# A change to a kernel

A Trainium2 kernel in raw Bass. Each change is traced through the code before it is run; then its result is given, and at the end why.

## The inputs

From the reference program:

~~~python
kernel_name = 'mk_macaron_d2_jaxref_r8_6a3c23'
~~~

The reference program's inputs, by name, type and shape:

~~~text
L0_attn_hidden_states: float32 [1, 1024, 512]
L0_attn_Wq: float32 [512, 4096]
L0_attn_bq: float32 [4096]
L0_attn_Wk: float32 [512, 4096]
L0_attn_bk: float32 [4096]
L0_attn_Wv: float32 [512, 4096]
L0_attn_bv: float32 [4096]
L0_attn_Wo: float32 [4096, 512]
L0_attn_bo: float32 [512]
L0_attn_gq: float32 [4096]
L0_attn_gk: float32 [4096]
L0_ffn_w12: float32 [1024, 512]
L0_ffn_b12: float32 [1024]
L0_ffn_w3: float32 [512, 512]
L0_ffn_b3: float32 [512]
L1_attn_Wq: float32 [4096, 512]
L1_attn_bq: float32 [4096]
L1_attn_Wk: float32 [1024, 512]
L1_attn_bk: float32 [1024]
L1_attn_Wv: float32 [1024, 512]
L1_attn_bv: float32 [1024]
L1_attn_Wo: float32 [512, 4096]
L1_attn_M: float32 [8, 128, 128]
L1_attn_z: float32 [8, 128]
L1_ffn_w_gate: float32 [1376, 512]
L1_ffn_w_up: float32 [1376, 512]
L1_ffn_w_down: float32 [512, 1376]
~~~

## The kernel

This version passes the check below. Parts that the changes do not touch are left out, as marked.

~~~python
from contextlib import ExitStack
import concourse.bass as bass
from concourse import mybir
F32 = mybir.dt.float32
F32R = mybir.dt.float32r
ALU = mybir.AluOpType
ACT = mybir.ActivationFunctionType
AX = mybir.AxisListType
P = 128
TOK = 1024
DM = 512
NT = TOK // P
KB = DM // P
HALF = 512
NH = TOK // HALF
# ... lines 16 to 20 left out
HEADS = 32
HD = 128
INNER = HEADS * HD
GROUP = HALF // HD
NGROUPS = HEADS // GROUP
# ... lines 26 to 31 left out
KVH = 8
# ... lines 33 to 36 left out
LINE = 32
def whole(n):
    return (n + LINE - 1) // LINE * LINE
def wait(eng, sem, value):
    if isinstance(value, int) and value <= 0:
        return
    eng.wait_ge(sem, value)
class Core:
    def __init__(self, nc, ctx):
# ... lines 46 to 48 left out
        self.cols_in = ctx.enter_context(nc.semaphore("cols_in"))
        self.x = ctx.enter_context(nc.sbuf_tensor("x", [P, NT, DM], F32))
        self.ident = ctx.enter_context(nc.sbuf_tensor("ident", [P, P], F32))
        self.ln = LayerNormBuffers(nc, ctx)
        self.half = self.ln.small[:, 5 * NT:5 * NT + 1]
        self.first = Chunk(nc, ctx, "first")
        self.second_raw = ctx.enter_context(nc.sbuf_tensor("second_raw", [P, CHUNK], F32))
        self.ps = [ctx.enter_context(nc.psum_tensor(f"ps{i}", [P, 2 * HALF], F32)) for i in range(4)]
# ... lines 57 to 64 stand in the diff
        s = self.sem_ctx.enter_context(self.nc.semaphore(name))
        self.sems.append(s)
        return s
    def open_block(self, ctx):
        nc = self.nc
# ... lines 70 to 77 left out
        block = ctx.enter_context(nc.Block())
        @block.gpsimd
        def _(pool):
            for a, b in zip(starts, ends):
                nc.gpsimd.sem_clear(range(a, b))
        return block
    def bank(self, b):
        return self.ps[b // 2][:, (b % 2) * HALF:(b % 2 + 1) * HALF]
class Chunk:
    def __init__(self, nc, ctx, name, n=CHUNK, raw=None):
        self.raw = raw or ctx.enter_context(nc.sbuf_tensor(f"{name}_raw", [P, n], F32))
        self.hi = ctx.enter_context(nc.sbuf_tensor(f"{name}_hi", [P, n], F32R))
        self.lo = ctx.enter_context(nc.sbuf_tensor(f"{name}_lo", [P, n], F32R))
    def parts(self, c, n=P):
        return self.hi[:, c:c + n], self.lo[:, c:c + n]
class Prefetch:
    def __init__(self, core, ctx, tag, following):
        self.nc, self.first, self.second_raw = core.nc, core.first, core.second_raw
        self.src, self.second = following[0], following[1] if len(following) > 1 else None
        self.n = self.src.shape[-1]
        self.s_second = core.semaphore(f"{tag}_second_in")
        self.s_in, self.s_hi, self.s_lo = (core.semaphore(f"{tag}_first_{n}") for n in ("in", "hi", "lo"))
    def load(self, sp):
        sp.dma_start(self.first.raw[:, :self.n], self.src).then_inc(self.s_in, 16)
        if self.second is not None:
            sp.dma_start(self.second_raw[:, :self.n], self.second).then_inc(self.s_second, 16)
            sp.wait_ge(self.s_second, 16)
# ... lines 105 to 108 left out
    def low(self, eng, engine):
        eng.wait_ge(self.s_hi, 1)
        engine.tensor_tensor(self.first.lo[:, :self.n], self.first.raw[:, :self.n],
                                     self.first.hi[:, :self.n], ALU.subtract).then_inc(self.s_lo, 1)
class LayerNormBuffers:
    def __init__(self, nc, ctx):
        def sb(name, shape, dt=F32):
            return ctx.enter_context(nc.sbuf_tensor(f"ln_{name}", shape, dt))
# ... lines 117 to 121 left out
        self.hi = sb("xT_hi", [P, KB, TOK], F32R)
        self.lo = sb("xT_lo", [P, KB, TOK], F32R)
class LayerNorm:
    STEPS = NT + 3
    def __init__(self, core, ctx, tag, banks, prefetch, ahead, ahead_at=NT):
        self.ahead_at = ahead_at
        self.prefetch, self.first_products = prefetch, ahead(core)
        self.core, self.nc, self.banks, b = core, core.nc, banks, core.ln
        self.stats, self.meanvar, self.var, self.sd, self.r0, self.corr, self.rstd, self.xn, self.hi, self.lo = (
            b.stats, b.meanvar, b.var, b.sd, b.r0, b.corr, b.rstd, b.xn, b.hi, b.lo)
        def sem(name):
            return core.semaphore(f"{tag}_ln_{name}")
# ... lines 134 to 153 left out
    def normalise(self, v, k):
        nc = self.nc
        t = k - 2
        if 0 <= t < NT:
            v.wait_ge(self.s_rstd, t + 1)
            wait(v, self.s_T, t - 1)
            nc.vector.tensor_scalar(self.xn[:, t % 2, :], self.core.x[:, t, :], self.meanvar[:, t, 0:1],
                                    self.rstd[:, t:t + 1], ALU.subtract, ALU.mult).then_inc(self.s_xn, 1)
        for t in [k - 3] if k < NT else {NT + 1: [NT - 3], NT + 2: [NT - 2, NT - 1]}.get(k, []):
            if t >= 0:
                v.wait_ge(self.s_hi, t + 1)
                nc.vector.tensor_tensor(self.lo[:, :, t * P:(t + 1) * P], self._psum(t),
                                        self.hi[:, :, t * P:(t + 1) * P], ALU.subtract).then_inc(self.s_lo, 1)
# ... lines 167 to 175 left out
    def newton(self, pool, k):
        nc = self.nc
        t = k - 1
        if 0 <= t < NT:
            c = slice(t, t + 1)
            pool.wait_ge(self.s_r0, t + 1)
            nc.gpsimd.tensor_tensor(self.corr[:, c], self.var[:, c], self.r0[:, c], ALU.mult).then_inc(self.s_corr, 1)
# ... lines 183 to 248 left out
def setup_block(core, ins, following, ahead):
    nc = core.nc
    with ExitStack() as ctx:
# ... lines 252 to 254 left out
        ln = LayerNorm(core, ctx, "setup", (6, 7), prefetch, ahead)
        block = core.open_block(ctx)
        @block.sync
        def _(sp):
            for t in range(NT):
                sp.dma_start(core.x[:, t, :], ins["x"][t * P:(t + 1) * P, :]).then_inc(loaded[t], 16)
# ... lines 261 to 291 left out
def ffn0_block(core, ins, tag, following, ahead):
    nc = core.nc
    x, xT = core.x, core.ln
    with ExitStack() as ctx:
        def sb(name, shape, dt=F32):
            return ctx.enter_context(nc.sbuf_tensor(f"{tag}_{name}", shape, dt))
        def sem(name):
            return core.semaphore(f"{tag}_{name}")
        prefetch = Prefetch(core, ctx, tag, following)
        ln = LayerNorm(core, ctx, tag, (6, 7), prefetch, ahead)
# ... lines 302 to 322 left out
        def _(sp):
            sp.dma_start(b12, ins["b12T"]).then_inc(bias_in, 16)
            sp.dma_start(b3[:], ins["b3"].partition_broadcast(P)).then_inc(b3_in, 16)
            for b in range(2, MB0):
                wait(sp, w_lo_done, b - 2)
                sp.dma_start(w[b % 2].raw[:], ins["w12"][b]).then_inc(w_in[b % 2], 16)
                if b == 2:
                    sp.dma_start(w3[:], ins["w3T"]).then_inc(w3_in, 16)
# ... lines 331 to 334 left out
        def _(pool):
            pool.wait_ge(b3_in, 16)
            nc.gpsimd.tensor_tensor(b3[:], b3[:], core.half.broadcast_to([P, DM]), ALU.mult).then_inc(biased, 1)
            pool.wait_ge(biased, 1)
            for u, (mb, th) in enumerate(units):
                nc.gpsimd.tensor_tensor(x[:, u, :], x[:, u, :], b3[:], ALU.add).then_inc(biased, 1)
# ... lines 341 to 350 left out
        def _(v):
            for u, (mb, th) in enumerate(units):
                x1, x2 = core.bank(2 * (u % 2)), core.bank(2 * (u % 2) + 1)
                if th == 0 and mb + 1 < MB0:
                    v.wait_ge(w_hi_done, mb + 1)
                    nxt = w[(mb + 1) % 2]
                    nc.vector.tensor_tensor(nxt.lo[:], nxt.raw[:], nxt.hi[:], ALU.subtract).then_inc(w_lo_done, 1)
# ... lines 358 to 370 left out
            for k in range(ln.STEPS):
                ln.vector_first(v, k)
                if k < NT:
                    v.wait_ge(down_done, k + 1)
                    v.wait_ge(biased, k + 2)
                    nc.vector.scalar_tensor_tensor(out=x[:, k, :], in0=core.bank(4 + k % 2), scalar=0.5,
                                                   in1=x[:, k, :], op0=ALU.mult, op1=ALU.add).then_inc(added, 1)
# ... lines 378 to 380 left out
        def _(act):
            def w_split(b):
                wait(act, w_in[b % 2], 16 * (b // 2))
                wait(act, up_done, NH * (b - 1) - 1)
                nc.scalar.activation(w[b % 2].hi[:], w[b % 2].raw[:], ACT.Copy).then_inc(w_hi_done, 1)
            def split(u):
                mb, th = units[u]
                act.wait_ge(h_done, u + 1)
                nc.scalar.activation(h_hi[:, mb, tok(th)], h[:, u % 2, :], ACT.Copy).then_inc(h_hi_done, 1)
            for u, (mb, th) in enumerate(units):
# ... lines 391 to 398 left out
                nc.scalar.activation(sig[:, u % 2, :], core.bank(2 * (u % 2)), ACT.Sigmoid,
                                     bias=b12[:, mb:mb + 1]).then_inc(sig_done, 1)
                if th == 0:
                    act.wait_ge(w3_in, 16)
                    nc.scalar.activation(w3_hi[:, mb, :], w3[:, mb, :], ACT.Copy).then_inc(w3_hi_done, 1)
# ... lines 404 to 409 left out
        def _(pe):
# ... lines 411 to 428 left out
            for k in range(ln.STEPS):
                if k < NT:
                    pe.wait_ge(h_lo_done, NH * (MB0 - 1) + k * P // HALF + 1)
# ... lines 432 to 434 left out
def qkv_block(core, ins, scratch):
    nc = core.nc
    with ExitStack() as ctx:
        def sb(name, shape, dt=F32):
            return ctx.enter_context(nc.sbuf_tensor(f"qkv_{name}", shape, dt))
        def sem(name):
            return core.semaphore(f"qkv_{name}")
        Q, K, V = range(3)
        UNITS = 8
        xT = core.ln
        w = [sb(f"w{t}", [P, KB, HALF]) for t in range(3)]
# ... lines 446 to 463 stand in the diff
        k_in, q_in, bo_in, bv_in = sem("k_in"), sem("q_in"), sem("bo_in"), sem("bv_in")
        kn_done, k0_hi_done = sem("kn_done"), sem("k0_hi_done")
# ... lines 466 to 472 stand in the diff
                body(g)
            body(NGROUPS - 1)
        def is_last(g):
            return isinstance(g, int) and g == NGROUPS - 1
        @block.sync
        def _(sp):
            def load(g, t):
                wait(sp, w_hi_done, (g - 1) * 3 + t + 1)
                wait(sp, w_lo_done, (g - 1) * 3 + t + 1)
                sp.dma_start(w[t][:], weights[t][bass.ds(g, 1)].rearrange("a p k n -> p (a k) n"))\
                    .then_inc(w_in[t], 16)
            load(0, Q)
            sp.dma_start(bo[:], ins["bo"].partition_broadcast(P)).then_inc(bo_in, 16)
# ... lines 486 to 518 stand in the diff
                act.wait_ge(w_in[t], (g + 1) * 16)
                wait(act, proj_done, (n - 2) * UNITS - 1)
                nc.scalar.activation(w_hi[t][:], w[t][:], ACT.Copy).then_inc(w_hi_done, 1)
            split(0, Q, 0)
            def body(g):
                for t in (Q, K, V):
                    n = g * 3 + t
                    if t < V:
                        split(n + 1, t + 1, g)
                    elif not is_last(g):
                        split(n + 1, Q, g + 1)
                    for u in range(UNITS):
                        if t == V:
# ... lines 532 to 537 stand in the diff
            act.wait_ge(ms_done, 1)
            nc.scalar.activation(sd, ms, ACT.Sqrt).then_inc(sd_done, 1)
            act.wait_ge(kn_done, 1)
            nc.scalar.activation(core.first.hi[:], core.kn[:], ACT.Copy).then_inc(k0_hi_done, 1)
        @block.vector
        def _(v):
            def split(n, t):
                v.wait_ge(w_hi_done, n + 1)
                nc.vector.tensor_tensor(w_lo[t][:], w[t][:], w_hi[t][:], ALU.subtract).then_inc(w_lo_done, 1)
            def factors():
                v.wait_ge(sums_done, 1)
                nc.vector.tensor_scalar(ms, core.bank(6)[:, 0:2 * NT].rearrange("p (a t) -> p a t", a=2),
                                        1.0 / INNER, RMS_EPS, ALU.mult, ALU.add).then_inc(ms_done, 1)
# ... lines 551 to 553 left out
                nc.vector.tensor_tensor(corr, ms, r0, ALU.mult).then_inc(rs_done, 1)
                v.wait_ge(rs_done, 2)
                nc.vector.tensor_tensor(corr, corr, r0, ALU.mult).then_inc(rs_done, 1)
                v.wait_ge(rs_done, 3)
                nc.vector.tensor_scalar(corr, corr, -0.5, 1.5, ALU.mult, ALU.add).then_inc(rs_done, 1)
                v.wait_ge(rs_done, 4)
                nc.vector.tensor_tensor(rs, r0, corr, ALU.mult).then_inc(rs_done, 1)
                v.wait_ge(rs_done, 5)
                nc.vector.tensor_scalar(core.rms[:, TOK:TOK + NT], rs[:, 0, :], float(HD) ** -0.5, None,
                                        ALU.mult).then_inc(rms_done, 1)
                nc.vector.tensor_tensor(diag[:], core.ident[:].unsqueeze(1).broadcast_to([P, NT, P]),
                                        rs[:, 1, :].unsqueeze(2).broadcast_to([P, NT, P]), ALU.mult)\
# ... lines 566 to 572 stand in the diff
                    if t < V or not is_last(g):
# ... lines 574 to 588 stand in the diff
                            v.wait_ge(spread_done, 1)
# ... lines 590 to 598 stand in the diff
            nc.gpsimd.memset(ones[:], 1.0)
            for t in (Q, K):
                nc.gpsimd.memset(acc[t][:], 0.0).then_inc(acc_done, 1)
            pool.wait_ge(acc_done, 2)
            pool.wait_ge(bo_in, 16)
            for t in range(NT):
                nc.gpsimd.tensor_tensor(core.x[:, t, :], core.x[:, t, :], bo[:], ALU.add)
            def body(g):
                for t in (Q, K):
                    for u in range(UNITS):
                        m = g * 16 + t * UNITS + u
                        pool.wait_ge(sq_done, m + 1)
                        pool.wait_ge(acc_done, m + 2)
                        part = acc[t][:, (u % 2) * HALF:(u % 2 + 1) * HALF]
                        nc.gpsimd.tensor_tensor(part, part, sq[:, u % 2, :], ALU.add).then_inc(acc_done, 1)
# ... lines 614 to 617 left out
        def _(pe):
            def sums():
                pe.wait_ge(acc_done, 2 + NGROUPS * 16)
# ... lines 621 to 625 left out
            def spread():
                pe.wait_ge(diag_done, 1)
                for th in range(NH):
                    last = nc.tensor.matmul(core.bank(4 + th), ones[:], diag[:, 4 * th:4 * th + 4, :],
                                            start=True, stop=True)
                last.then_inc(spread_done, 1)
            def body(g):
                for t in (Q, K, V):
                    n = g * 3 + t
                    start = isinstance(g, int) and g == 0 and t == Q
                    if not start:
                        pe.wait_ge(w_lo_done, n + 1)
                    for u in range(UNITS):
                        if start and u == FIRST * NH:
                            pe.wait_ge(w_lo_done, 1)
                        if start and u in (0, NH):
                            continue
                        wait(pe, res_done, n * UNITS + u - 3)
                        if t == V:
                            s = slice(u * P, (u + 1) * P)
                            pairs = [((xT.hi[:, k, s], xT.lo[:, k, s]), (w_hi[t][:, k, :], w_lo[t][:, k, :]))
                                     for k in range(KB)]
                        else:
                            c = slice(u // 2 * HD, (u // 2 + 1) * HD)
                            s = slice((u % 2) * HALF, (u % 2 + 1) * HALF)
                            pairs = [((w_hi[t][:, k, c], w_lo[t][:, k, c]) if not start or u >= FIRST * NH
                                      else core.first.parts((k * FIRST + u // NH) * HD),
                                      (xT.hi[:, k, s], xT.lo[:, k, s])) for k in range(KB)]
                        product(nc, core.bank(u % 4), pairs).then_inc(proj_done, 2 if start and u == NH - 1 else 1)
                        if is_last(g) and t == V and u == AT_SUMS:
                            sums()
                        if is_last(g) and t == V and u == AT_SPREAD:
                            spread()
            groups(pe, body)
def attention_block(core, ins, scratch, following, ahead):
    nc = core.nc
    x = core.x
    T_LAG, PV_LAG, OUT_LAG, WO_LAG = 2, 6, 10, 12
    BODY = 2 * NT
    STEPS = HEADS * NT
    with ExitStack() as ctx:
        def sb(name, shape, dt=F32):
            return ctx.enter_context(nc.sbuf_tensor(f"at_{name}", shape, dt))
        def sem(name):
# ... lines 670 to 680 stand in the diff
        probs = [sb(f"probs{i}", [P, TOK]) for i in range(4)]
# ... lines 682 to 691 stand in the diff
        s_pv, s_y_hi, s_y_lo = sem("pv_done"), sem("y_hi_done"), sem("y_lo_done")
        s_wo, s_added = sem("wo_done"), sem("added")
        prefetch = Prefetch(core, ctx, "at", following)
# ... lines 695 to 701 stand in the diff
        def steps(eng, step):
            for l in range(BODY):
                step(0, l)
            with eng.Fori(1, STEPS // BODY - 1) as i:
                for l in range(BODY):
# ... lines 707 to 715 left out
        def final(i, l):
            k = BODY * i + l - WO_LAG - (HEADS - 1) * NT if isinstance(i, int) else -1
# ... lines 718 to 720 left out
            return (BODY // 4 * i + (l - lag) // 4), (m // 4) % 2, m // NT, m % 4
        def next_head(i, l):
            h = 2 * i + l // NT + 1
            return h, (l // NT + 1) % 2, not isinstance(h, int) or h < HEADS
        @block.sync
# ... lines 726 to 759 stand in the diff
                    v_part(h, hp)
                if l == 0 and isinstance(i, int) and i == 0:
                    v_part(0, 0)
                if l % NT == 5 and exists(i, l):
                    hh, par = 2 * i + l // NT, l // NT
                    part_lo(o2[par][1][:], o_raw[:], o2[par][0][:], o_lo, hh + 1, o_hi)
# ... lines 766 to 773 left out
        def _(act):
            def k_split(h, hp):
                wait(act, kn_done, h)
                wait(act, s_scores, (h - 1) * NT)
                nc.scalar.activation(k2[hp][0], kn[:], ACT.Copy).then_inc(k_hi, 1)
# ... lines 779 to 785 stand in the diff
                if l % 4 == OUT_LAG % 4 and exists(i, l, OUT_LAG):
                    J, jp, _, _ = lagging(i, l, OUT_LAG)
                    act.wait_ge(s_pv, J + 1)
                    wait(act, s_wo, 4 * (J - 1))
                    nc.scalar.activation(y2[jp][0][:], core.bank(PV_BANK), ACT.Copy).then_inc(s_y_hi, 1)
                if exists(i, l, T_LAG):
                    q = p - T_LAG
                    J, jp, _, w = lagging(i, l, T_LAG)
                    for b in range(2):
# ... lines 795 to 797 left out
                        nc.scalar.activation(
                            pT2[jp][0][:, 4 * b:4 * b + 4, w * P:(w + 1) * P],
                            T_BANKS[:, b * HALF:(b + 1) * HALF].rearrange("p (k n) -> p k n", k=4),
                            ACT.Copy).then_inc(s_pT_hi, 1)
                if exists(i, l):
                    act.wait_ge(s_bias, p + 1)
                    wait(act, s_T, 2 * (p - 4) + 2)
                    nc.scalar.activation(probs[l % 4][:], scores(l)[:], ACT.Exp, bias=nbias[:, l % 4:l % 4 + 1],
                                         scale=rq[:, l % NT:l % NT + 1], accum_out=sums[:, l % 4:l % 4 + 1])\
                        .then_inc(s_exp, 1)
                h, hp, there = next_head(i, l)
                if l % NT == 1 and there:
                    k_split(h, hp)
                if l % NT == 7 and there:
                    v_part(h, hp)
                if l == 0 and isinstance(i, int) and i == 0:
                    v_part(0, 0)
                if l % NT == 5 and exists(i, l):
                    hh, par = 2 * i + l // NT, l // NT
                    act.wait_ge(o_in, (hh + 1) * 16)
                    wait(act, s_wo, (hh - 1) * NT)
                    nc.scalar.activation(o2[par][0][:], o_raw[:], ACT.Copy).then_inc(o_hi, 1)
                if last_heads(i) and l == 12:
                    prefetch.high(act)
                if final(i, l) is not None:
                    ln.scalar(act, final(i, l))
            steps(act, step)
            for k in range(NT, ln.STEPS):
# ... lines 826 to 847 stand in the diff
                    J, jp, _, _ = lagging(i, l, OUT_LAG)
                    v.wait_ge(s_y_hi, J + 1)
                    nc.vector.tensor_tensor(y2[jp][1][:], core.bank(PV_BANK), y2[jp][0][:], ALU.subtract)\
                        .then_inc(s_y_lo, 1)
                if exists(i, l):
                    v.wait_ge(s_scores, p + 1)
                    nc.vector.reduce_max(maxes[:, l % 4:l % 4 + 1], scores(l)[:], AX.X).then_inc(s_max, 1)
                    v.wait_ge(s_max, p + 1)
                    nc.vector.tensor_scalar(nbias[:, l % 4:l % 4 + 1], maxes[:, l % 4:l % 4 + 1],
                                            rq[:, l % NT:l % NT + 1], -1.0, ALU.mult, ALU.mult).then_inc(s_bias, 1)
                if exists(i, l, T_LAG):
                    q = p - T_LAG
                    _, jp, _, w = lagging(i, l, T_LAG)
                    for b in range(2):
                        v.wait_ge(s_pT_hi, 2 * q + b + 1)
                        out = (slice(None), slice(4 * b, 4 * b + 4), slice(w * P, (w + 1) * P))
                        nc.vector.tensor_tensor(
                            pT2[jp][1][out], T_BANKS[:, b * HALF:(b + 1) * HALF].rearrange("p (k n) -> p k n", k=4),
                            pT2[jp][0][out], ALU.subtract).then_inc(s_pT_lo, 1)
# ... lines 867 to 869 left out
                if exists(i, l, WO_LAG):
# ... lines 871 to 875 left out
                    v.wait_ge(s_rsum, p - WO_LAG + 1)
                    wait(v, s_added, p - WO_LAG)
                    nc.vector.scalar_tensor_tensor(out=x[:, tile, :], in0=core.bank(WO_BANK), scalar=rsums[:, c:c + 1],
                                                   in1=x[:, tile, :], op0=ALU.mult, op1=ALU.add)\
                        .then_inc(s_added, 1)
# ... lines 881 to 893 stand in the diff
                ln.vector(v, k)
        @block.tensor
        def _(pe):
            def step(i, l):
                p = BODY * i + l
                if exists(i, l):
                    qt, hp = l % NT, l // NT
                    (qh, ql), (kh, kl) = q2[hp], k2[hp]
                    if isinstance(i, int) and 2 * i + hp == 0:
                        kh, kl = core.first.hi, core.first.lo
                    elif qt == 0:
# ... lines 905 to 912 stand in the diff
                        m = slice(n * HALF, (n + 1) * HALF)
                        last = product(nc, scores(l)[:, m], [((qh[:, s], ql[:, s]), (kh[:, m], kl[:, m]))])
                    last.then_inc(s_scores, 1)
                if exists(i, l, T_LAG):
# ... lines 917 to 924 left out
                if exists(i, l, WO_LAG):
                    J, jp, hp, w = lagging(i, l, WO_LAG)
                    if w == 0:
                        pe.wait_ge(s_y_lo, J + 1)
                        if jp == 0:
                            pe.wait_ge(o_lo, 2 * i + (l - WO_LAG) // NT + 1)
                    wait(pe, s_added, p - WO_LAG)
                    s = slice(w * P, (w + 1) * P)
                    product(nc, core.bank(WO_BANK), [((y2[jp][0][:, s], y2[jp][1][:, s]),
                                                      (o2[hp][0][:], o2[hp][1][:]))]).then_inc(s_wo, 1)
                if exists(i, l, PV_LAG):
                    J, jp, hp, c = lagging(i, l, PV_LAG)
                    if c == 0:
                        pe.wait_ge(s_pT_lo, 8 * J + 8)
                        wait(pe, s_y_lo, J)
                        if jp == 0:
                            pe.wait_ge(v_lo, 2 * i + (l - PV_LAG) // NT + 1)
# ... lines 942 to 956 left out
class Truncation:
    def __init__(self, core, ctx, tag):
        self.nc = nc = core.nc
        def sb(name):
            return ctx.enter_context(nc.sbuf_tensor(f"{tag}_{name}", [P, 2, HALF], F32))
        def sem(name):
            return core.semaphore(f"{tag}_{name}")
# ... lines 964 to 972 left out
    def magnitude(self, act, n, scale=1.0):
# ... lines 974 to 993 left out
    def signed(self, engine, eng, n, out):
# ... lines 995 to 997 left out
        engine.tensor_tensor(out, self.near[:, s, :], self.sign[:, s, :], ALU.mult).then_inc(self.s_out, 1)
def ffn1_block(core, ins, tag, following=None, ahead=None, out=None):
    nc = core.nc
    x, xT = core.x, core.ln
    with ExitStack() as ctx:
        def sb(name, shape, dt=F32):
            return ctx.enter_context(nc.sbuf_tensor(f"{tag}_{name}", shape, dt))
        def sem(name):
            return core.semaphore(f"{tag}_{name}")
        prefetch = Prefetch(core, ctx, tag, following) if out is None else None
        ln = LayerNorm(core, ctx, tag, (4, 5), prefetch, ahead, NT - 1) if out is None else None
# ... lines 1009 to 1022 left out
        down_done, added, stored = sem("down_done"), sem("added"), sem("stored")
# ... lines 1024 to 1030 left out
        def _(sp):
            for b in range(IB):
                if b >= 2:
                    wait(sp, w_lo_done, b - 2)
                    sp.dma_start(w[b % 2].raw[:], ins["wgu"][b]).then_inc(w_in[b % 2], 16)
                wait(sp, wd_lo_done, b - 1)
                sp.dma_start(wd[b % 2][:], ins["wdT"][b]).then_inc(wd_in[b % 2], 16)
# ... lines 1038 to 1041 left out
            else:
                for t in range(NT):
                    sp.wait_ge(added, t + 1)
                    sp.dma_start(out[t * P:(t + 1) * P, :], x[:, t, :]).then_inc(stored, 16)
                sp.wait_ge(stored, 16 * NT)
# ... lines 1047 to 1068 left out
        def _(act):
            def w_split(b):
                wait(act, w_in[b % 2], 16 * (b // 2))
                wait(act, up_done, NH * (b - 1) - 1)
                nc.scalar.activation(w[b % 2].hi[:], w[b % 2].raw[:], ACT.Copy).then_inc(w_hi_done, 1)
            for n in range(UP_UNITS + 1):
                if n < UP_UNITS:
                    b, th = n // NH, n % NH
                    if th == 0:
# ... lines 1078 to 1080 left out
                        nc.scalar.activation(wd_hi[:, b, :], wd[b % 2][:], ACT.Copy).then_inc(wd_hi_done, 1)
# ... lines 1082 to 1097 left out
        def _(v):
# ... lines 1099 to 1102 left out
            for n in range(UP_UNITS + 1):
                if n < UP_UNITS:
# ... lines 1105 to 1108 left out
                    nc.vector.scalar_tensor_tensor(out=silu[:, n % 2, :], in0=up_bank(n, 0),
                                                   scalar=1.0 / QSCALE, in1=sig[:, n % 2, :],
                                                   op0=ALU.mult, op1=ALU.mult).then_inc(silu_done, 1)
                    v.wait_ge(silu_done, n + 1)
                    wait(v, tr.s_sign, n - 1)
                    nc.vector.tensor_tensor(tr.clipped[:, n % 2, :], up_bank(n, 1),
                                            silu[:, n % 2, :], ALU.mult).then_inc(prod_done, 1)
# ... lines 1116 to 1119 left out
            def add(t):
                v.wait_ge(tr.s_out, UP_UNITS + t + 1)
                nc.vector.scalar_tensor_tensor(out=x[:, t, :], in0=q8[:, t % 2, :], scalar=0.5, in1=x[:, t, :],
                                               op0=ALU.mult, op1=ALU.add).then_inc(added, 1)
# ... lines 1124 to 1143 left out
        def _(pe):
# ... lines 1145 to 1163 left out
            for k in range(NT + AFTER):
                if k < NT:
                    wait(pe, tr.s_clip, UP_UNITS + k - 1)
                    pe.wait_ge(tr.s_out, NH * (IB - 1) + k * P // HALF + 1)
# ... lines 1168 to 1170 left out
def retrieval_block(core, ins, following, ahead):
    nc = core.nc
    x, xT = core.x, core.ln
    with ExitStack() as ctx:
        def sb(name, shape, dt=F32):
            return ctx.enter_context(nc.sbuf_tensor(f"rt_{name}", shape, dt))
        def sem(name):
            return core.semaphore(f"rt_{name}")
        prefetch = Prefetch(core, ctx, "rt", following)
        ln = LayerNorm(core, ctx, "rt", (6, 7), prefetch, ahead)
# ... lines 1181 to 1184 left out
        bq = sb("bq", [P, LINE])
# ... lines 1186 to 1205 left out
        UNITS = KVH * NH
# ... lines 1207 to 1214 left out
        def _(sp):
            sp.dma_start(bq[:, 0:KVH], ins["bq1T"]).then_inc(bq_in, 16)
            for h in range(KVH):
# ... lines 1218 to 1221 left out
                if h + 2 < KVH:
                    wait(sp, w_lo_done, h)
                    sp.dma_start(raws[h % 2][:, :HEADW], ins["heads"][h + 2]).then_inc(w_in[h % 2], 16)
# ... lines 1225 to 1228 left out
        def _(pool):
# ... lines 1230 to 1235 left out
            for n in range(UNITS):
# ... lines 1237 to 1242 left out
                nc.gpsimd.tensor_tensor(two[:, 0, :], two[:, 0, :], two[:, 1, :], ALU.add).then_inc(wo_pairs, 1)
# ... lines 1244 to 1249 left out
        def _(act):
# ... lines 1251 to 1257 left out
            for n in range(UNITS + LAG + 1):
# ... lines 1259 to 1270 left out
                if n < UNITS:
                    act.wait_ge(sig_done, n + 1)
                    wait(act, nd_done, n - 1)
                    nc.scalar.activation(sig_hi[:, n % 2, :], sig[:, n % 2, :], ACT.Copy).then_inc(sig_hi_done, 1)
                if n % NH == 1 and n > 1:
                    act.wait_ge(wo_summed, n // NH)
                    nc.scalar.activation(wo_hi[:, n // NH - 1, :], wo_sum(n // NH - 1), ACT.Copy).then_inc(wo_hi_done, 1)
# ... lines 1278 to 1283 left out
        def _(v):
            v.wait_ge(bq_in, 16)
            for n in range(UNITS + LAG + 1):
                h, th = n // NH, n % NH
                if n < UNITS:
                    wait(v, q_done, n)
                    wait(v, sig_lo_done, n - 1)
                    nc.vector.tensor_scalar(sig[:, n % 2, :], core.bank(n % 2), bq[:, h:h + 1], 0.0,
                                            ALU.add, ALU.min).then_inc(neg_done, 1)
# ... lines 1293 to 1312 left out
                if m >= 0:
                    v.wait_ge(ret_hi_done, m + 1)
                    nc.vector.tensor_tensor(ret_lo[:, m // NH, tok(m)], core.bank(6 + m % 2),
                                            ret_hi[:, m // NH, tok(m)], ALU.subtract).then_inc(ret_lo_done, 1)
# ... lines 1317 to 1320 left out
                if th == 0 and 1 <= h <= KVH:
                    v.wait_ge(wo_pairs, NH * h)
                    nc.vector.tensor_tensor(wo_sum(h - 1), wo[2 * (h - 1) % WO_RING][:, 0, :], wo_sum(h - 1),
                                            ALU.add).then_inc(wo_summed, 1)
# ... lines 1325 to 1333 left out
        def _(pe):
# ... lines 1335 to 1369 left out
            pe.wait_ge(er_done, UNITS)
            project(0, ready)
            num_den(UNITS - 2)
            back(UNITS - 3)
            project(1, ready)
            num_den(UNITS - 1)
            back(UNITS - 2)
            pe.wait_ge(wo_lo_done, KVH)
            for k in range(ln.STEPS):
                if k < NT:
                    pe.wait_ge(ret_lo_done, UNITS - NH + k * P // HALF + 1)
                    wait(pe, added, k - 1)
                    project(k, rest if k < 2 else ready + rest).then_inc(y_done, 1)
                if k == 0:
# ... lines 1384 to 1390 stand in the diff
    with ExitStack() as ctx:
        core = Core(nc, ctx)
        wq_first = ins["Wq_first"].rearrange("p k n -> p (k n)")
        setup_block(core, ins, following=(ins["w12"][0], ins["w12"][1]), ahead=ffn0_first)
        ffn0_block(core, ins, "f0a", following=(wq_first,), ahead=qkv_first)
        with ExitStack() as attention:
            core.open_attention(attention)
            qkv_block(core, ins, scratch)
            attention_block(core, ins, scratch, following=(ins["w12"][0], ins["w12"][1]), ahead=ffn0_first)
        ffn0_block(core, ins, "f0b", following=(ins["wgu"][0], ins["wgu"][1]), ahead=ffn1_first)
        ffn1_block(core, ins, "f1a", following=(ins["heads"][0], ins["heads"][1]), ahead=retrieval_first)
        retrieval_block(core, ins, following=(ins["wgu"][0], ins["wgu"][1]), ahead=ffn1_first)
        ffn1_block(core, ins, "f1b", out=out)
def kernel(**inputs):
# ... lines 1405 to 1413 left out
    def cols(b):
# ... lines 1415 to 1440 left out
    ins = {n: nc.dram_tensor(f"in_{n}", v.shape, mybir.dt.from_np(v.dtype), kind="ExternalInput").ap()
# ... lines 1442 to 1446 left out
~~~

## The check

Each version is built for the chip and then run in the instruction-level simulator with its race detector on. The run must end, and the outputs must be finite and agree with the reference within bounds. A version can fail by a data race, a semaphore race, a deadlock, NaN or inf, wrong values, a read of memory that it has not written, or a refusal by the build. The simulator fills memory that was never written with NaN and refuses most reads of bytes that still belong to an earlier tile.

## Change 1, to the kernel above

~~~diff
--- before.py
+++ after.py
@@ -57,8 +57,8 @@
     def open_attention(self, ctx):
         nc = self.nc
         self.rms = ctx.enter_context(nc.sbuf_tensor("rms", [P, TOK + whole(NT)], F32))
-        self.k_raw, self.q_raw, self.kn = (ctx.enter_context(nc.sbuf_tensor(n, [P, TOK], F32))
-                                           for n in ("k_raw", "q_raw", "kn"))
+        self.k_raw, self.kn = (ctx.enter_context(nc.sbuf_tensor(n, [P, TOK], F32)) for n in ("k_raw", "kn"))
+        self.q0 = tuple(ctx.enter_context(nc.sbuf_tensor(n, [P, TOK], F32R)) for n in ("q0_hi", "q0_lo"))
         self.cols = {n: ctx.enter_context(nc.sbuf_tensor(f"col_{n}", [P, HEADS], F32))
                      for n in ("bq", "bk", "gq", "gk")}
     def semaphore(self, name):
@@ -446,18 +446,22 @@
         w_hi = [sb(f"w{t}_hi", [P, KB, HALF], F32R) for t in range(3)]
         w_lo = [sb(f"w{t}_lo", [P, KB, HALF], F32R) for t in range(3)]
         res = [sb(f"res{i}", [P, HALF]) for i in range(4)]
+        q_hi = [sb(f"q_hi{i}", [P, HALF], F32R) for i in range(4)]
+        q_lo = [sb(f"q_lo{i}", [P, HALF], F32R) for i in range(4)]
         sq = sb("sq", [P, 2, HALF])
         acc = [sb(f"acc{t}", [P, TOK]) for t in (Q, K)]
         ones = sb("ones", [P, P])
+        gain_now = sb("gain_now", [P, LINE])[:, 0:GROUP]
         bo = sb("bo", [P, DM])
-        bv = sb("bv", [P, INNER])
+        bv = sb("bv", [P, HALF])
         ms, sd, r0, corr, rs = (sb(n, [P, whole(2 * NT)])[:, 0:2 * NT].rearrange("p (a t) -> p a t", a=2)
                                 for n in ("ms", "sd", "r0", "corr", "rs"))
         diag = sb("diag", [P, NT, P])
         w_in = [sem(f"w_in{t}") for t in range(3)]
         w_hi_done, w_lo_done, proj_done, res_done = (sem(n) for n in
                                                      ("w_hi_done", "w_lo_done", "proj_done", "res_done"))
-        stored = [sem(f"stored{i}") for i in range(4)]
+        stored, q_stored = ([sem(f"{n}{i}") for i in range(4)] for n in ("stored", "q_stored"))
+        gain_done, q_hi_done, q_lo_done = sem("gain_done"), sem("q_hi_done"), sem("q_lo_done")
         sq_done, acc_done, sums_done, ms_done, sd_done, rs_done, diag_done, spread_done, rms_done = (
             sem(n) for n in ("sq_done", "acc_done", "sums_done", "ms_done", "sd_done", "rs_done", "diag_done",
                              "spread_done", "rms_done"))
@@ -466,7 +470,7 @@
         AT_SUMS, AT_SPREAD = 1, 3
         block = core.open_block(ctx)
         weights = [ins["Wq"], ins["Wk"], ins["Wv"]]
-        bias = [core.cols["bq"], core.cols["bk"]]
+        bias, gain = [core.cols["bq"], core.cols["bk"]], core.cols["gq"]
         def groups(eng, body):
             body(0)
             with eng.Fori(1, NGROUPS - 1) as g:
@@ -486,33 +490,41 @@
             for n in core.cols:
                 sp.dma_start(core.cols[n][:], ins[n]).then_inc(core.cols_in, 16)
             load(0, K)
-            sp.dma_start(bv[:], ins["bv"].partition_broadcast(P)).then_inc(bv_in, 16)
             def body(g):
                 for t in (Q, K, V):
                     if t == Q:
                         load(g, V)
+                        sp.dma_start(bv[:], ins["bv"][bass.ds(g * HALF, HALF)].partition_broadcast(P)).then_inc(bv_in, 16)
                     elif not is_last(g):
                         load(g + 1, t - 1)
                     elif t == V:
                         for i in range(4):
-                            sp.wait_ge(stored[i], 6 * 16)
+                            sp.wait_ge(stored[i], 4 * 16)
+                            sp.wait_ge(q_stored[i], 2 * 32)
                         sp.dma_start(core.k_raw[:], scratch["k"][0]).then_inc(k_in, 16)
-                        sp.dma_start(core.q_raw[:], scratch["q"][0]).then_inc(q_in, 16)
+                        for part, n in zip(core.q0, ("q_hi", "q_lo")):
+                            sp.dma_start(part[:].bitcast(F32), scratch[n][0]).then_inc(q_in, 16)
                     for u in range(UNITS):
+                        def halves(n):
+                            return scratch[n][bass.ds(g * GROUP + u // 2, 1), :, (u % 2) * HALF:(u % 2 + 1) * HALF]\
+                                .rearrange("a p n -> p (a n)")
+                        if t == Q:
+                            sp.wait_ge(q_lo_done, g * UNITS + u + 1)
+                            sp.dma_start(halves("q_hi"), q_hi[u % 4][:].bitcast(F32)).then_inc(q_stored[u % 4], 16)
+                            sp.dma_start(halves("q_lo"), q_lo[u % 4][:].bitcast(F32)).then_inc(q_stored[u % 4], 16)
+                            continue
                         sp.wait_ge(res_done, g * 24 + t * UNITS + u + 1)
                         if t == V:
-                            dst = scratch["v"][bass.ds(g * GROUP, GROUP), :, u, :].rearrange("h p d -> p h d")
-                            src = res[u % 4][:].rearrange("p (h d) -> p h d", h=GROUP)
+                            sp.dma_start(scratch["v"][bass.ds(g * GROUP, GROUP), :, u, :].rearrange("h p d -> p h d"),
+                                         res[u % 4][:].rearrange("p (h d) -> p h d", h=GROUP))\
+                                .then_inc(stored[u % 4], 16)
                         else:
-                            dst = scratch["qk"[t]][bass.ds(g * GROUP + u // 2, 1), :,
-                                                   (u % 2) * HALF:(u % 2 + 1) * HALF]\
-                                .rearrange("a p n -> p (a n)")
-                            src = res[u % 4][:]
-                        sp.dma_start(dst, src).then_inc(stored[u % 4], 16)
+                            sp.dma_start(halves("k"), res[u % 4][:]).then_inc(stored[u % 4], 16)
             groups(sp, body)
             for i in range(4):
-                sp.wait_ge(stored[i], NGROUPS * 6 * 16)
-            sp.wait_ge(q_in, 16)
+                sp.wait_ge(stored[i], NGROUPS * 4 * 16)
+                sp.wait_ge(q_stored[i], NGROUPS * 2 * 32)
+            sp.wait_ge(q_in, 32)
         @block.scalar
         def _(act):
             def split(n, t, g):
@@ -532,6 +544,12 @@
                             continue
                         m = g * 16 + t * UNITS + u
                         act.wait_ge(res_done, n * UNITS + u + 1)
+                        if t == Q:
+                            if u == 0:
+                                act.wait_ge(gain_done, g + 2)
+                            wait(act, q_stored[u % 4], (g * 2 + u // 4) * 32)
+                            nc.scalar.activation(q_hi[u % 4][:], res[u % 4][:], ACT.Copy,
+                                                 scale=gain_now[:, u // 2:u // 2 + 1]).then_inc(q_hi_done, 1)
                         wait(act, acc_done, m + 2 - 1)
                         nc.scalar.activation(sq[:, u % 2, :], res[u % 4][:], ACT.Square).then_inc(sq_done, 1)
             groups(act, body)
@@ -566,7 +584,16 @@
                     .then_inc(diag_done, 1)
             split(0, Q)
             v.wait_ge(core.cols_in, 16 * len(core.cols))
-            v.wait_ge(bv_in, 16)
+            nc.vector.tensor_tensor(gain[:], gain[:], core.cols["gk"][:], ALU.mult).then_inc(gain_done, 1)
+            v.wait_ge(gain_done, 1)
+            def next_gain(g):
+                nc.vector.tensor_copy(gain_now, gain[:, bass.ds(g * GROUP, GROUP)]).then_inc(gain_done, 1)
+            def q_low(g, u):
+                v.wait_ge(q_hi_done, g * UNITS + u + 1)
+                nc.vector.scalar_tensor_tensor(out=q_lo[u % 4][:], in0=res[u % 4][:],
+                                               scalar=gain[:, bass.ds(g * GROUP + u // 2, 1)], in1=q_hi[u % 4][:],
+                                               op0=ALU.mult, op1=ALU.subtract).then_inc(q_lo_done, 1)
+            next_gain(0)
             def body(g):
                 for t in (Q, K, V):
                     n = g * 3 + t
@@ -574,15 +601,25 @@
                         split(n + 1, (t + 1) % 3)
                     for u in range(UNITS):
                         wait(v, proj_done, n * UNITS + u)
-                        wait(v, stored[u % 4], (g * 6 + t * 2 + u // 4) * 16)
+                        if 4 <= t * UNITS + u < UNITS + 4:
+                            v.wait_ge(q_lo_done, g * UNITS + t * UNITS + u - 3)
+                        else:
+                            wait(v, stored[u % 4], (g * 4 + max(t * 2 - 2 + u // 4, 0)) * 16)
                         wait(v, sq_done, g * 16 + max(min(t * UNITS + u - 3, 16), 0))
                         if t == V:
-                            nc.vector.tensor_tensor(res[u % 4][:], core.bank(u % 4), bv[:, bass.ds(g * HALF, HALF)],
-                                                    ALU.add).then_inc(res_done, 1)
+                            if u == 0:
+                                v.wait_ge(bv_in, (g + 1) * 16)
+                                if not is_last(g):
+                                    next_gain(g + 1)
+                            nc.vector.tensor_tensor(res[u % 4][:], core.bank(u % 4), bv[:], ALU.add).then_inc(res_done, 1)
                         else:
                             nc.vector.tensor_scalar(res[u % 4][:], core.bank(u % 4),
                                                     bias[t][:, bass.ds(g * GROUP + u // 2, 1)], None, ALU.add)\
                                 .then_inc(res_done, 1)
+                            if t == Q and u >= 1:
+                                q_low(g, u - 1)
+                            elif t == K and u == 0:
+                                q_low(g, UNITS - 1)
                         if is_last(g) and t == V and u == AT_SUMS + 1:
                             factors()
                         if is_last(g) and t == V and u == AT_SPREAD + 1:
@@ -590,9 +627,8 @@
                             nc.vector.tensor_copy(core.rms[:, 0:TOK], core.ps[2][:]).then_inc(rms_done, 1)
                             v.wait_ge(k_in, 16)
                             v.wait_ge(rms_done, 2)
-                            nc.vector.scalar_tensor_tensor(out=core.kn[:], in0=core.k_raw[:],
-                                                           scalar=core.cols["gk"][:, 0:1], in1=core.rms[:, 0:TOK],
-                                                           op0=ALU.mult, op1=ALU.mult).then_inc(kn_done, 1)
+                            nc.vector.tensor_tensor(core.kn[:], core.k_raw[:], core.rms[:, 0:TOK], ALU.mult)\
+                                .then_inc(kn_done, 1)
             groups(v, body)
         @block.gpsimd
         def _(pool):
@@ -670,11 +706,13 @@
             return core.semaphore(f"at_{name}")
         def pair(name, shape):
             return [(sb(f"{name}{i}_hi", shape, F32R), sb(f"{name}{i}_lo", shape, F32R)) for i in range(2)]
-        k_raw, q_raw, v_raw = core.k_raw, core.q_raw, sb("v_raw", [P, NT, HD])
+        k_raw, v_raw = core.k_raw, sb("v_raw", [P, NT, HD])
         o_raw = sb("o_raw", [P, DM])
         kn = core.kn
-        k2, q2 = ([(xT[:, 2 * i, :], xT[:, 2 * i + 1, :]) for i in range(2)] for xT in (core.ln.hi, core.ln.lo))
-        v2 = pair("v", [P, NT, HD])
+        k2 = [(core.ln.hi[:, 2 * i, :], core.ln.hi[:, 2 * i + 1, :]) for i in range(2)]
+        q2 = [tuple(part[:] for part in core.q0), (core.ln.lo[:, 0, :], core.ln.lo[:, 1, :])]
+        v2 = [tuple(core.ln.lo[:, k, :].rearrange("p (t d) -> p t d", d=HD) for k in (2, 3)),
+              tuple(sb(n, [P, NT, HD], F32R)[:] for n in ("v_hi", "v_lo"))]
         o2 = pair("o", [P, DM])
         pT2 = pair("pT", [P, NT, HALF])
         y2 = pair("y", [P, HALF])
@@ -682,10 +720,11 @@
         small = sb("small", [P, whole(3 * 4 + BODY)])
         maxes, nbias, sums = (small[:, 4 * i:4 * i + 4] for i in range(3))
         rsums = small[:, 12:12 + BODY]
-        k_in, q_in, v_in, o_in = (sem(f"{n}_in") for n in ("k", "q", "v", "o"))
+        k_in, v_in, o_in = (sem(f"{n}_in") for n in ("k", "v", "o"))
+        q_in = [sem(f"q{i}_in") for i in range(2)]
         kn_done = sem("kn_done")
-        k_hi, k_lo, q_hi, q_lo, v_hi, v_lo, o_hi, o_lo = (
-            sem(f"{n}_done") for n in ("k_hi", "k_lo", "q_hi", "q_lo", "v_hi", "v_lo", "o_hi", "o_lo"))
+        k_hi, k_lo, v_hi, v_lo, o_hi, o_lo = (
+            sem(f"{n}_done") for n in ("k_hi", "k_lo", "v_hi", "v_lo", "o_hi", "o_lo"))
         s_scores, s_max, s_bias, s_exp, s_rsum = (
             sem(n) for n in ("scores_done", "max_done", "bias_done", "exp_done", "rsum_done"))
         s_T, s_pT_hi, s_pT_lo = sem("transposed"), sem("pT_hi_done"), sem("pT_lo_done")
@@ -695,7 +734,6 @@
         ln = LayerNorm(core, ctx, "at", (2, 3), prefetch, ahead)
         block = core.open_block(ctx)
         rk, rq = core.rms[:, 0:TOK], core.rms[:, TOK:TOK + NT]
-        gq, gk = core.cols["gq"], core.cols["gk"]
         T_BANKS, PV_BANK, WO_BANK = core.ps[2], 6, 7
         def scores(l):
             return core.ps[l % 2]
@@ -726,34 +764,42 @@
         def _(sp):
             def load(dst, src, h, arrived):
                 sp.dma_start(dst, src[bass.ds(h, 1)].rearrange("a p n -> p (a n)")).then_inc(arrived, 16)
-            def head(h):
+            def head(h, hp):
                 if not isinstance(h, int) or h >= 1:
                     wait(sp, kn_done, h - 1)
                     load(k_raw[:], scratch["k"], h, k_in)
-                    wait(sp, q_lo, h)
-                    load(q_raw[:], scratch["q"], h, q_in)
+                    wait(sp, s_scores, (h - 1) * NT)
+                    for part, n in zip(q2[hp], ("q_hi", "q_lo")):
+                        load(part.bitcast(F32), scratch[n], h, q_in[hp])
                 wait(sp, v_lo, h)
                 wait(sp, v_hi, h)
                 load(v_raw[:].rearrange("p t d -> p (t d)"), scratch["v_flat"], h, v_in)
                 wait(sp, o_lo, h)
                 wait(sp, o_hi, h)
                 load(o_raw[:], ins["Wo"], h, o_in)
-            head(0)
-            head(1)
-            with sp.Fori(2, HEADS) as h:
-                head(h)
+            head(0, 0)
+            head(1, 1)
+            with sp.Fori(1, HEADS // 2) as i:
+                for hp in range(2):
+                    head(2 * i + hp, hp)
             prefetch.load(sp)
         @block.gpsimd
         def _(pool):
             def part_lo(dst, a, b, done, count, arrived):
                 pool.wait_ge(arrived, count)
                 nc.gpsimd.tensor_tensor(dst, a, b, ALU.subtract).then_inc(done, 1)
+            def k_norm(h):
+                pool.wait_ge(k_in, h * 16)
+                wait(pool, k_hi, h - 1)
+                nc.gpsimd.tensor_tensor(kn[:], k_raw[:], rk, ALU.mult).then_inc(kn_done, 1)
             def k_part(h, hp):
                 part_lo(k2[hp][1], kn[:], k2[hp][0], k_lo, h, k_hi)
             def v_part(h, hp):
-                part_lo(v2[hp][1][:], v_raw[:], v2[hp][0][:], v_lo, h + 1, v_hi)
+                part_lo(v2[hp][1], v_raw[:], v2[hp][0], v_lo, h + 1, v_hi)
             def step(i, l):
                 h, hp, there = next_head(i, l)
+                if l % NT == 0 and there:
+                    k_norm(h)
                 if l % NT == 1 and there:
                     k_part(h, hp)
                 if l % NT == 7 and there:
@@ -779,7 +825,7 @@
             def v_part(h, hp):
                 act.wait_ge(v_in, (h + 1) * 16)
                 wait(act, s_pv, 2 * h - 2)
-                nc.scalar.activation(v2[hp][0][:], v_raw[:], ACT.Copy).then_inc(v_hi, 1)
+                nc.scalar.activation(v2[hp][0], v_raw[:], ACT.Copy).then_inc(v_hi, 1)
             nc.scalar.preload_act_table(ACT.Exp)
             def step(i, l):
                 p = BODY * i + l
@@ -826,22 +872,6 @@
                 ln.scalar(act, k)
         @block.vector
         def _(v):
-            def k_part(h):
-                v.wait_ge(k_in, h * 16)
-                wait(v, k_lo, h - 1)
-                nc.vector.scalar_tensor_tensor(out=kn[:], in0=k_raw[:], scalar=gk[:, bass.ds(h, 1)], in1=rk,
-                                               op0=ALU.mult, op1=ALU.mult).then_inc(kn_done, 1)
-            def q_high(h, hp):
-                wait(v, q_in, h * 16)
-                wait(v, s_scores, (h - 1) * NT)
-                nc.vector.tensor_scalar(q2[hp][0], q_raw[:], gq[:, bass.ds(h, 1)], None, ALU.mult)\
-                    .then_inc(q_hi, 1)
-            def q_low(h, hp):
-                v.wait_ge(q_hi, h + 1)
-                nc.vector.scalar_tensor_tensor(out=q2[hp][1], in0=q_raw[:], scalar=gq[:, bass.ds(h, 1)],
-                                               in1=q2[hp][0], op0=ALU.mult, op1=ALU.subtract).then_inc(q_lo, 1)
-            q_high(0, 0)
-            q_low(0, 0)
             def step(i, l):
                 p = BODY * i + l
                 if l % 4 == OUT_LAG % 4 and exists(i, l, OUT_LAG):
@@ -881,13 +911,6 @@
                     if final(i, l) is not None:
                         v.wait_ge(s_added, STEPS - NT + final(i, l) + 1)
                         ln.vector(v, final(i, l))
-                h, hp, there = next_head(i, l)
-                if l % NT == 0 and there:
-                    k_part(h)
-                if l % NT == 3 and there:
-                    q_high(h, hp)
-                if l % NT == 4 and there:
-                    q_low(h, hp)
             steps(v, step)
             for k in range(NT, ln.STEPS):
                 ln.vector_first(v, k)
@@ -905,8 +928,7 @@
                         pe.wait_ge(k_hi, 2 * i + hp)
                         pe.wait_ge(k_lo, 2 * i + hp)
                     if qt == 0:
-                        pe.wait_ge(q_hi, 2 * i + hp + 1)
-                        pe.wait_ge(q_lo, 2 * i + hp + 1)
+                        wait(pe, q_in[hp], 32 * (i + hp))
                     wait(pe, s_exp, p - 1)
                     s = slice(qt * P, (qt + 1) * P)
                     for n in range(NH):
@@ -1384,7 +1406,7 @@
                     back(UNITS - 1)
                 ln.tensor(pe, k)
 def macaron(nc, ins, out):
-    scratch = {n: nc.dram_tensor(f"scratch_{n}", [HEADS, P, TOK], F32).ap() for n in "qk"}
+    scratch = {n: nc.dram_tensor(f"scratch_{n}", [HEADS, P, TOK], F32).ap() for n in ("k", "q_hi", "q_lo")}
     v = nc.dram_tensor("scratch_v", [HEADS, P, NT, HD], F32).ap()
     scratch["v"] = v
     scratch["v_flat"] = v.rearrange("h p t d -> h p (t d)")
~~~

### Trace

1. Hunks in order.
- `open_attention`: `q_raw` goes; `q0_hi`, `q0_lo` [P, TOK] F32R come.
- qkv buffers: `q_hi`, `q_lo` x4 and `gain_now` are new; `bv` shrinks to [P, HALF]. Semaphores `q_stored` x4, `gain_done`, `q_hi_done`, `q_lo_done` are new.
- qkv sync: `bv` loads per group, Q units store two halves, and the counts on `stored` change.
- qkv scalar: a scaled Copy into `q_hi`.
- qkv vector: gain product, `next_gain`, `q_low`, new waits before `res`, and `kn` without `gk`.
- attention buffers: `q2[0]` is `core.q0`, `q2[1]` is `ln.lo[:, 0:2]`, `v2[0]` is `ln.lo[:, 2:4]`; `q_in` becomes a pair.
- attention sync: q halves load straight into `q2`. Pool gains `k_norm`; vector loses `k_part`, `q_high`, `q_low`.
- PE waits on `q_in[hp]`. The scratch set is now `k`, `q_hi`, `q_lo`.

2. Space in qkv, in bytes. `CHUNK` is 1024, since `first.hi[:]` takes `kn[:]`. Persistent: x 16384, ident 512, xT hi/lo 32768, first 12288, second_raw 4096, xn 4096 if [P,2,DM], and about 640 for small, stats and meanvar (shapes partly left out): 70784. Attention scope: rms 4224, k_raw and kn 8192, q0 8192, cols 512: 21120. qkv: w sets 73728, res 8192, q_hi/q_lo 16384, sq 4096, acc 8192, ones 512, gain_now 128, bo 2048, bv 2048, five smalls 640, diag 4096: 120064. Total 211968. The Trainium skill's SBUF page gives about 208 KiB usable, 212992. It fits by about 900, with left-out shapes as the uncertainty.

3. Space in attention: 91904 + v_raw 4096 + o_raw 2048 + v2[1] 8192 + o2 8192 + pT2 65536 + y2 8192 + probs 16384 + small 128 = 204672. It fits, and is smaller than before.

4. `res` reuse. Could slot 0 be overwritten while still read? Linear units are Q 0-7, K 8-15, V 16-23. Q u=4, g=0 waits `q_lo_done` 0+4-3 = 1, so `q_low(0,0)` is done, and that waited `q_hi_done` 1. K u=3 waits 8+3-3 = 8, and `q_low(7)` is issued after K u=0, so it is already queued. K u=4 waits `stored` g*4+1, the K u=0 store. V u=0 waits g*4+2, V u=4 g*4+3, and the next group's Q u=0 (g+1)*4. Each slot has two K and two V stores per group, which matches. The Square readers keep their `sq_done` wait. Closed.

5. `q_hi`/`q_lo` reuse. Scalar at g=0, u=4 waits `q_stored[0]` 32; at g=1, u=0 it waits 64; at g=7, u=4 it waits 15*32. Each slot gains 32 per Q unit. `q_low` waits `q_hi_done` g*8+u+1, so it inherits the same wait. The store pair waits `q_lo_done`, which covers both buffers. Can two pairs mix on a semaphore? The next pair needs the next `q_hi`, which needed the full previous 32. Closed.

6. Gain. The product raises `gain_done` to 1, and `next_gain(0)` to 2. Scalar at g=0 waits 2; g=7 waits 9, which `next_gain(7)` gives at V u=0 of g=6. Is `gain_now` overwritten under Scalar? Before that point Vector ran `q_low(g, 7)`, whose wait is all eight `q_hi_done`. `gain` itself is complete by `v.wait_ge(gain_done, 1)`.

7. `bv`. The group g load follows SP's wait on `res_done` for the last V unit of g-1, that is (g-1)*24+24, so every reader of the old slice has completed. Vector waits `bv_in` (g+1)*16. The slice ends at 7*512+512 = 4096 = INNER, in bounds.

8. A cycle in qkv? SP at Q u=7 waits `q_low(7)`, which follows Vector K u=0. That needs K weights, loaded before this Q body (`load(0, K)` or at V of g-1), and Vector's V split, whose load SP issued at Q start. K u=0 needs only `q_lo_done` g*8+5. Scalar reaches its V split after Q u=7, which needs `q_stored` of u=3, already issued by SP. Scalar's Q u=0 gain wait comes from an earlier V, or at g=0 from `next_gain(0)`. No cycle appears.

9. Head 0 read back. In the last group SP waits `stored[i]` 64 and `q_stored[i]` 64, all of group 0. Each K/V store is gated on the previous one in its slot through `res_done`, so no later increments stand in. `q_in` reaches 32 before the block ends. `kn` reads `k_raw` after `k_in` 16 and `rms` after `rms_done` 2.

10. Arithmetic. Feature d sits on partition d, so the sum of gq*q*gk*k equals the sum of (gq*gk*q)*k. Square still reads unscaled `res`, so the RMS factors are unchanged. Head 0 uses the same convention in `kn`. Head index g*GROUP+u//2 agrees between `gain_now[:, u//2]` and `gain[:, ds]`.

11. Operands. A per-partition `scale` on ACTIVATE is a pointer operand, allowed by the Trainium skill's ScalarE page. Both ends of each q DMA are F32, the SBUF end by `bitcast`, so HWDGE is not asked to cast. The bytes were rounded to F32R by Scalar or Vector before storing. Would the builder object to an F32R operand filled by an F32-viewed DMA? The Trainium skill does not say, so this stays a residual risk.

12. Attention q loads. Head 1: SP writes `q2[1]` at the block start; xT's readers ended with the qkv block. PE waits `q_in[1]` 32*(0+1). Head 2: SP waits `s_scores` 8, so head 0 is done; PE waits `q_in[0]` 32*1. Head 31 (i=15): SP waits 240, heads 0-29 done; PE waits 32*16 = 512, and 16 pairs were loaded. Pairs on one semaphore are separated by PE's own wait. Closed.

13. `k_norm` on Pool. Head 1: `k_in` 16, `k_hi` 0. Head 2: `k_in` 32, `k_hi` 1, so Scalar's read of `kn` is done. What of Pool's own `k_part(1)` read of `kn`, formerly guarded by `k_lo`? Pool's `o_lo` 1 follows it, SP waits for `o_lo` 1 in `head(1)` before it issues head 2's k load, and `k_norm(2)` waits for that load by `k_in` 32. The GPSIMD page of the Trainium skill says each core finishes its share of N before N+1 and works its own 16 partitions. Both operations use identical partitions, so the cross-core warning does not apply. `k_part(h)` reads `kn` after `k_hi` h, which implies `kn_done` h. SP reloads `k_raw` after `kn_done` h-1.

14. A cycle in attention? Head h's q load waits for scores up to p=(h-1)*8-1. The v load behind it needs `v_part(h-1)` at p=(h-2)*8+7, and serves `v_part(h)` at p=(h-1)*8+7. The o load waits for the part at p=(h-1)*8+5; the next k serves p=h*8. Every dependency points to earlier steps.

15. Sharing `ln.lo` with the final LayerNorm. `final` starts at p = 12+248 = 260. Scores end at p=255, so `q2[1]` is free. Head 30, the last in `v2[0]`, ends its PV products around p=253. Head 31 uses the separate `v_hi`/`v_lo` tensors. Vector's `s_added` wait follows PE's later products, and PE matmuls complete in program order. `v_part(0, 0)` writes `ln.lo` only after the block boundary. Closed.

16. Nothing traced fails. The riskiest new access is the final LayerNorm's write over `q2[1]` and `v2[0]` in `ln.lo`; `v.wait_ge(s_added, STEPS - NT + final(i, l) + 1)` closes it. The thin SBUF margin and the bitcast F32R fill remain as doubts. The forecast is a pass.

Verdict before the run: it passes the check (chance of passing: 82 in 100).

### Result

The version passed the check. It also gave the right result on a Trainium2 chip.

## Why change 1 passed

A near version failed with a data race:

~~~text
PsumBankConflict: PSUM bank conflict (core 0): DVE READ(ps0) and the earlier Activation READ(ps0) both use PSUM bank 0, partitions 0-31, and nothing orders them: the earlier instruction is Activation instruction #60 and engine DVE is only synchronized with Activation instructions through #59.
Prior Instruction I-1521 : ACT Activation wait:S[qkv_acc_done]>=1 out=[dt.float32@qkv_sq_set:[[1024, 128], [1, 512]]] in=[dt.float32@ps0_set:[[1024, 128], [1, 512]], dt.float32@col_bq_set:[[32, 128], [1, 1]], 1, 0] func=ActivationFunctionType.Square  update:S[qkv_sq_done]++1
[cut]
~~~

From that version to this one (the hunks that bear on the fault; 4 others are left out):

~~~diff
--- before.py
+++ after.py
@@ -546,12 +544,13 @@
                             continue
                         m = g * 16 + t * UNITS + u
-                        wait(act, proj_done, n * UNITS + u)
+                        act.wait_ge(res_done, n * UNITS + u + 1)
+                        if t == Q:
+                            if u == 0:
+                                act.wait_ge(gain_done, g + 2)
+                            wait(act, q_stored[u % 4], (g * 2 + u // 4) * 32)
+                            nc.scalar.activation(q_hi[u % 4][:], res[u % 4][:], ACT.Copy,
+                                                 scale=gain_now[:, u // 2:u // 2 + 1]).then_inc(q_hi_done, 1)
                         wait(act, acc_done, m + 2 - 1)
-                        nc.scalar.activation(sq[:, u % 2, :], core.bank(u % 4), ACT.Square,
-                                             bias=bias[t][:, bass.ds(g * GROUP + u // 2, 1)]).then_inc(sq_done, 1)
-                        if t == Q:
-                            act.wait_ge(res_done, n * UNITS + u + 1)
-                            wait(act, q_stored[u % 4], (g * 2 + u // 4) * 32)
-                            nc.scalar.activation(q_hi[u % 4][:], res[u % 4][:], ACT.Copy).then_inc(q_hi_done, 1)
+                        nc.scalar.activation(sq[:, u % 2, :], res[u % 4][:], ACT.Square).then_inc(sq_done, 1)
             groups(act, body)
             act.wait_ge(ms_done, 1)
@@ -599,21 +602,23 @@
                     for u in range(UNITS):
                         wait(v, proj_done, n * UNITS + u)
-                        if t != Q or u < 4:
+                        if 4 <= t * UNITS + u < UNITS + 4:
+                            v.wait_ge(q_lo_done, g * UNITS + t * UNITS + u - 3)
+                        else:
                             wait(v, stored[u % 4], (g * 4 + max(t * 2 - 2 + u // 4, 0)) * 16)
-                        col = bass.ds(g * GROUP + u // 2, 1)
+                        wait(v, sq_done, g * 16 + max(min(t * UNITS + u - 3, 16), 0))
                         if t == V:
                             if u == 0:
                                 v.wait_ge(bv_in, (g + 1) * 16)
+                                if not is_last(g):
+                                    next_gain(g + 1)
                             nc.vector.tensor_tensor(res[u % 4][:], core.bank(u % 4), bv[:], ALU.add).then_inc(res_done, 1)
-                        elif t == K:
-                            nc.vector.tensor_scalar(res[u % 4][:], core.bank(u % 4), bias[t][:, col], None, ALU.add)\
+                        else:
+                            nc.vector.tensor_scalar(res[u % 4][:], core.bank(u % 4),
+                                                    bias[t][:, bass.ds(g * GROUP + u // 2, 1)], None, ALU.add)\
                                 .then_inc(res_done, 1)
-                            if u == 0:
+                            if t == Q and u >= 1:
+                                q_low(g, u - 1)
+                            elif t == K and u == 0:
                                 q_low(g, UNITS - 1)
-                        else:
-                            nc.vector.tensor_scalar(res[u % 4][:], core.bank(u % 4), bias[t][:, col], gain[:, col],
-                                                    ALU.add, ALU.mult).then_inc(res_done, 1)
-                            if u >= 1:
-                                q_low(g, u - 1)
                         if is_last(g) and t == V and u == AT_SUMS + 1:
                             factors()
@@ -673,5 +678,4 @@
                             continue
                         wait(pe, res_done, n * UNITS + u - 3)
-                        wait(pe, sq_done, squares(g, t, u))
                         if t == V:
                             s = slice(u * P, (u + 1) * P)
~~~

The change could most easily have broken at Scalar's Square in the qkv block. The new version runs `nc.scalar.activation(sq[:, u % 2, :], res[u % 4][:], ACT.Square)` after `act.wait_ge(res_done, n * UNITS + u + 1)`, so Vector is the only engine that evacuates projection banks 0 to 3. PE reuses a bank after `wait(pe, res_done, n * UNITS + u - 3)`, which covers that one reader.

The near version squared straight from `core.bank(u % 4)`. Scalar and Vector waited for the same `proj_done` count (0 at m = 0, which `wait` skips) and neither waited for the other's read, so nothing ordered their reads of one bank. The message names this pair: a DVE read of ps0 against Activation #60, the Square with `wait:S[qkv_acc_done]>=1` (m = 0), with DVE synchronized through #59. The rule comes from the message and from the PSUM page of the Trainium skill: two engines may not access one bank and quadrant at once, reads against reads included.

With Square on `res`, the protection moves to SBUF. Vector's `wait(v, sq_done, g * 16 + max(min(t * UNITS + u - 3, 16), 0))` holds each slot: V u=0 waits for 13 squares, the thirteenth being K u=4, the slot's last user. `q_lo_done` covers the `q_hi` and `q_lo` readers, and `stored` the K and V stores.

The trace in hindsight. The forecast was right. Step 4 came nearest the decisive place: it closed the `res` slots but did not ask which engines read the projection banks, and step 16 ranked `ln.lo` as riskiest instead. Step 8 is false in "K u=0 needs only `q_lo_done` g*8+5": Vector there also waits for `proj_done` (g*3+1)*8 and `sq_done` g*16+5. Scalar issues those five squares during Q, so no cycle follows. Step 2 rested on left-out shapes and found about 900 bytes spare; the build settles that the kernel fits. The build and the correct chip result settle step 11's doubt for these F32R tiles, filled from the scratch tensors through `bitcast(F32)` DMAs.

To carry over. When a change adds or moves a reader of matmul output, list every engine reading that PSUM bank and find the wait between each pair, reads included. If the reader is moved to an SBUF copy, check that the copy's next overwrite waits for it.
